# A change to a kernel

A Trainium2 kernel in raw Bass. Each change is traced through the code before it is run; then its result is given, and at the end why.

## The inputs

From the reference program:

~~~python
kernel_name = 'mk_dlrm_tower_d1_rec_r8_2dd2ba'
~~~

The reference program's inputs, by name, type and shape:

~~~text
dense_ctx: float32 [512, 16]
ids: int32 [512, 32]
tbl_0: float32 [1000, 16]
tbl_1: float32 [1250, 16]
tbl_2: float32 [125000, 16]
tbl_3: float32 [1000, 16]
tbl_4: float32 [1000, 16]
tbl_5: float32 [1000, 16]
tbl_6: float32 [1000, 16]
tbl_7: float32 [125000, 16]
tbl_8: float32 [1000, 16]
tbl_9: float32 [12500, 16]
tbl_10: float32 [12500, 16]
tbl_11: float32 [12500, 16]
tbl_12: float32 [1000, 16]
tbl_13: float32 [1000, 16]
tbl_14: float32 [1250, 16]
tbl_15: float32 [125000, 16]
tbl_16: float32 [1250, 16]
tbl_17: float32 [1250, 16]
tbl_18: float32 [1000, 16]
tbl_19: float32 [12500, 16]
tbl_20: float32 [125000, 16]
tbl_21: float32 [12500, 16]
tbl_22: float32 [1250, 16]
tbl_23: float32 [125000, 16]
tbl_24: float32 [125000, 16]
tbl_25: float32 [125000, 16]
tbl_26: float32 [1000, 16]
tbl_27: float32 [1000, 16]
tbl_28: float32 [1250, 16]
tbl_29: float32 [1000, 16]
tbl_30: float32 [1000, 16]
tbl_31: float32 [1250, 16]
W_top1: float32 [208, 512]
b_top1: float32 [512]
W_top2: float32 [512, 256]
b_top2: float32 [256]
W_top3: float32 [256, 1]
L0_rec_W0: float32 [32, 32, 64]
L0_rec_W1: float32 [32, 64, 64]
L0_rec_W2: float32 [32, 64, 64]
~~~

## The kernel

This version passes the check below. Parts that the changes do not touch are left out, as marked.

~~~python
from contextlib import ExitStack
import concourse.bass as bass
from concourse import mybir
B, M, D, K = 512, 32, 16, 64
P = 128
NCH = B // P
GRP = 512
PAIR = 2 * GRP
COLS = P * D
NT0 = M // 2 // 4 + 1
NQ = NT0 - 1
NT = M * K // P
# ... lines 13 to 25 stand in the diff
        self.x0, self.split, self.turn = x0, split, turn
# ... lines 27 to 33 stand in the diff
                if self.by_pool(ph, t):
# ... lines 35 to 41 stand in the diff
        return self.vector[ph, t] + (not self.by_pool(ph, t))
    def pool_after(self, ph, t):
# ... lines 44 to 80 stand in the diff
    ALU, ACT, AX = mybir.AluOpType, mybir.ActivationFunctionType, mybir.AxisListType
    ctx = ExitStack()
    with ctx:
        def sb(name, shape, dt=f32):
            return ctx.enter_context(nc.sbuf_tensor(name, shape, dt))
        def ps(name, shape, dt=f32):
            return ctx.enter_context(nc.psum_tensor(name, shape, dt))
        def sem(name):
            return ctx.enter_context(nc.semaphore(name))
        x0_dram = nc.dram_tensor("x0_dram", (NCH, 2, M, PAIR), f32, kind="Internal").ap()
        x0b = sb("x0b", [P, 2, NT, PAIR])
        w1_sb = sb("w1_sb", [P, NT, K])
        w2_sb = sb("w2_sb", [P, NT, K])
        w0_sb = sb("w0_sb", [P, NT0, K])
# ... lines 95 to 101 stand in the diff
        x0_t = sb("x0_t", [P, 2, COLS // P // 4 * K])
        ident_f = sb("ident_f", [P, P])
        x_pool = sb("x_pool", [P, 2, PAIR])
        z_v = sb("z_v", [P, RING_V, PAIR])
        z_g = sb("z_g", [P, RING_G, PAIR])
        z_a = sb("z_a", [P, RING_A, PAIR])
        x3 = sb("x3", [P, PAIR])
        features = sb("features", [P, 2, B])
        wt1_b = sb("wt1_b", [P, H1])
        b1_sb = sb("b1_sb", [P, H1 // P])
        b2_sb = sb("b2_sb", [P, H2 // P])
        raw = z_g[:, 0, 0:M * D].rearrange("p (q j d) -> p q j d", q=2, d=D)
        rows_first = z_a[:, 0, 0:M * D].rearrange("p (h j d) -> p h j d", h=2, d=D)
        base_sb = z_g[:, 1, 0:M].bitcast(i32)
        base_first_sb = z_g[:, 1, M:M + M // 2].bitcast(i32)
        early = x0b[:, 1, :, :].rearrange("p t c -> p (t c)")
        w0_all = early[0:M, 0:M * K]
        w0_all_t = early[0:M, M * K:2 * M * K]
# ... lines 120 to 125 stand in the diff
        wt3 = late[:, 4096:4098]
        h1 = late[:, 5120:5120 + H1 // P * B].rearrange("p (t c) -> p t c", c=B)
        h2 = late[:, 7168:7168 + H2 // P * B].rearrange("p (t c) -> p t c", c=B)
        y_sb = late[:, 8192:8192 + P]
        acc = ps("acc", [P, 2, GRP])
# ... lines 131 to 137 stand in the diff
        part0_done, rest1_done, part1_done = sem("part0_done"), sem("rest1_done"), sem("part1_done")
        split_done = sem("split_done")
        turn_done, parts_t_done = sem("turn_done"), sem("parts_t_done")
        x0_turned, x0_copied, ident_done = sem("x0_turned"), sem("x0_copied"), sem("ident_done")
        x0_stored = [sem(f"x0_stored_{p}") for p in range(2)]
        x0b_in = [[sem(f"x0b_in_{p}_{g}") for g in range(NG)] for p in range(2)]
        q_ready = sem("q_ready")
        z_v_made, z_g_made, z_a_made = sem("z_v_made"), sem("z_g_made"), sem("z_a_made")
        z_v_free, z_g_free, z_a_free = sem("z_v_free"), sem("z_g_free"), sem("z_a_free")
        x_ps_done = [sem(f"x_ps_done_{p}") for p in range(2)]
        acts_out = [sem(f"acts_out_{p}") for p in range(2)]
        acts_free = [sem(f"acts_free_{p}") for p in range(2)]
        gathered_first = [sem(f"gathered_first_{i}") for i in range(3)]
        ids_first_ready, ids_all_ready = sem("ids_first_ready"), sem("ids_all_ready")
        top_b_in = sem("top_b_in")
        shifted_a, shifted_v = sem("shifted_a"), sem("shifted_v")
        split_first = [sem(f"split_first_{p}") for p in range(2)]
        turn_first = [sem(f"turn_first_{p}") for p in range(2)]
        parts_t_a = [sem(f"parts_t_a_{p}") for p in range(2)]
# ... lines 157 to 168 stand in the diff
            return rows_first[p * K:(p + 1) * K, h, js, :].rearrange("p j d -> p d j")
        def layer0_z(n, first):
            return z_v[:, n % RING_V, :] if first else z_a[:, n % RING_A, :]
        def all_gathered(c):
            return 16 * M * c
        def steps_at(hooks, ph, t):
            for at, step in hooks:
                if at == (ph, t):
# ... lines 177 to 179 left out
        def _(sp):
            def load(c, p, g):
                for first, (lo, hi) in BANDS:
# ... lines 183 to 199 stand in the diff
                    .then_inc(ids_in, 16)
# ... lines 201 to 219 stand in the diff
            sp.wait_ge(y_done, 1)
            sp.dma_start(out.rearrange("(c b) o -> c (o b)", b=P), y_sb[0:P:P // NCH, :]).then_inc(y_out, 16)
# ... lines 222 to 277 stand in the diff
            act.dma_start(w0_sb[:, 0:NT0 - 1, :], w0_mh.rearrange("(t p) k -> p t k", p=P)).then_inc(w0_in, 16)
            act.dma_start(w0_add, w0_hm.rearrange("(t p) k -> p t k", p=P)).then_inc(w0_in, 16)
            act.dma_start(w0_all, w0.rearrange("m h k -> m (h k)")).then_inc(w0_in, 16)
            act.dma_start(w0_all_t, w0_t.rearrange("m h k -> m (h k)")).then_inc(w0_in, 16)
            act.dma_start(w0_twice, w0_diag).then_inc(w0_in, 16)
            for w_sb, w, loaded in ((w1_sb, w1, w1_in), (w2_sb, w2, w2_in)):
                for quarter, first in enumerate((NT, 0, 0, NT)):
                    half = w[first * K:(first + NT) * K, :].rearrange("(t q h) k -> q h t k", q=2, h=M)
                    act.dma_start(w_sb[quarter * M:(quarter + 1) * M, :, :], half[quarter % 2]).then_inc(loaded, 16)
            act.wait_ge(zero_done, 4)
            act.dma_start(wt1_b[0:K + D, :], w_top1[P:3 * K + D, :]).then_inc(top_b_in, 16)
            act.dma_start(features[K:K + D, 1, :], dense_t).then_inc(top_b_in, 16)
            act.dma_start(b1_sb[:, :], b_top1).then_inc(consts_in, 16)
            act.dma_start(b2_sb[:, :], b_top2).then_inc(consts_in, 16)
            def part0(lo=0, hi=M):
                act.activation(parts[:, :, 0, lo:hi], rows[:, lo:hi, :].rearrange("p m d -> p d m"),
                               ACT.Copy).then_inc(part0_done, 1)
            def part1(lo=0, hi=M):
                act.activation(parts[:, :, 1, lo:hi], rows[:, lo:hi, :].rearrange("p m d -> p d m"),
                               ACT.Copy).then_inc(part1_done, 1)
            def turn(c):
                act.wait_ge(turn_done, c)
                for p in range(2):
                    act.activation(parts_t[:, p * PAIR:(p + 1) * PAIR].rearrange("p (d b) -> p d b", b=K),
                                   turned.rearrange("p (d q b) -> p q d b", q=2, b=K)[:, p, :, :],
                                   ACT.Copy).then_inc(parts_t_done, 1)
            def store_first(p):
                act.wait_ge(x0_turned, p + 1)
                act.activation(x0_t[:, p, :].rearrange("p (h k b) -> p h k b", h=2, b=K),
                               x0_first_ps(p).rearrange("p (k h b) -> p h k b", k=2, b=K), ACT.Copy)\
                    .then_inc(x0_copied, 1)
                act.wait_ge(x0_copied, p + 1)
                for h in range(2):
                    act.dma_start(x0_dram[0, p, h * M // 2:(h + 1) * M // 2, :].rearrange("m (d n) -> (m d) n", n=P),
                                  x0_t[:, p, h * P:(h + 1) * P]).then_inc(x0_stored[p], 16)
            def store_x0(c):
                for p in range(2):
                    act.wait_ge(x0_stored[p], 16 * (c + 1))
                act.wait_ge(x0_turned, c + 2)
                act.activation(x0_t[:, :, :].rearrange("p q (k b) -> p q k b", b=K),
                               q_ps[:, 0:GRP].rearrange("p (k q b) -> p q k b", q=2, b=K), ACT.Copy)\
# ... lines 319 to 357 stand in the diff
                act.wait_ge(gathered_first[step], 16 * (hi - lo))
                act.activation(rows_first[mine, 0, js, :], raw[0:K, p, js, :], ACT.Copy).then_inc(shifted_a, 1)
                act.wait_ge(shifted_a, step + 1)
                act.wait_ge(shifted_v, step + 1)
                for k, made in ((0, part0_done), (1, part1_done)):
                    if k == 1:
                        act.wait_ge(rest1_done, step + 1)
                    for h in range(2):
                        last = act.activation(first_part(k, p, h, js), rest_first(p, h, js), ACT.Copy)
                    last.then_inc(made, 1)
            for i in range(2):
                first_parts(i, 0, *STEPS[i:i + 2])
                if i == 0:
                    store_first(0)
# ... lines 372 to 417 stand in the diff
                act.activation(h1[:, n, :], x_ps[:, n // 2, (n % 2) * GRP:(n % 2 + 1) * GRP], ACT.Relu,
                               bias=b1_sb[:, n:n + 1]).then_inc(mlp_act, 1)
            for n in range(H2 // P):
                act.wait_ge(mlp_mm, H1 // P + n + 1)
                act.activation(h2[:, n, :], q_ps[:, n * GRP:(n + 1) * GRP], ACT.Relu,
                               bias=b2_sb[:, n:n + 1]).then_inc(mlp_act, 1)
            act.wait_ge(mlp_mm, (H1 + H2) // P + 1)
            act.activation(y_sb, acc[:, 0, 0:P], ACT.Copy).then_inc(y_done, 1)
        @block.vector
        def _(dve):
            dve.wait_ge(ids_in, 48)
            dve.tensor_tensor(ids_first[:, :, :], ids_first[:, :, :],
                              base_first_sb.rearrange("p (o j) -> p o j", o=1).to_broadcast([P, 2, M // 2]),
# ... lines 431 to 436 stand in the diff
            dve.memset(features[K:P, 1, :], 0.0).then_inc(zero_done, 1)
            dve.wait_ge(ids_all_in, 32)
            dve.tensor_tensor(ids_all[:, :, :], ids_all[:, :, :],
                              base_sb.rearrange("p (o f) -> p o f", o=1).to_broadcast([P, NCH, M]),
                              ALU.add).then_inc(ids_all_ready, 1)
            for p in range(2):
                dve.sem_inc(acts_free[p], 1)
# ... lines 444 to 458 left out
            dve.sem_inc(w0_ready, 1)
# ... lines 460 to 469 left out
            def sums(layer, p, c):
                n = 3 * c + layer
# ... lines 472 to 479 stand in the diff
                def shift():
                    dve.wait_ge(gathered_first[step], 16 * (hi - lo))
                    dve.tensor_copy(rows_first[mine, 1, js, :], raw[K:P, p, js, :]).then_inc(shifted_v, 1)
                def rest1():
                    dve.wait_ge(part0_done, step + 1)
                    for h in range(2):
                        last = dve.tensor_tensor(rows_first[mine, h, js, :], rows_first[mine, h, js, :],
                                                 first_part(0, p, h, js).rearrange("p d j -> p j d"), ALU.subtract)
                    last.then_inc(rest1_done, 1)
                def rest2():
                    dve.wait_ge(part1_done, step + 1)
                    for h in range(2):
                        last = dve.tensor_tensor(first_part(2, p, h, js), rest_first(p, h, js),
                                                 first_part(1, p, h, js), ALU.subtract)
                    if hi == M // 2:
                        last.then_inc(split_first[p], 1)
                return [shift, rest1, rest2]
            def half_x(layer, p):
                for half in range(2):
                    made = dve.tensor_scalar(x_ps[half * K:(half + 1) * K, p, GRP:PAIR], acc[K:P, p, :], 0.0,
# ... lines 500 to 506 stand in the diff
                else:
                    hooks.append((SUM_BEFORE, lambda: sums(2, 1, c - 1)))
                if not last:
                    hooks += [(count.split[0], lambda: split1(c + 4)),
                              (count.split[1], lambda: split2(c + 4).then_inc(split_done, 1))]
                for ph in count.phases:
                    layer, p = ph
                    for t in range(NT):
                        steps_at(hooks, ph, t)
                        if count.by_pool(ph, t):
                            continue
                        k = count.vector[ph, t]
                        if t == 0 and first and (layer - 1, p) in SHARED[1:]:
                            dve.wait_ge(z_v_free, RING_V + count.vector_after((layer - 1, p), NT - 1))
                            half_x(layer - 1, p)
# ... lines 522 to 529 stand in the diff
                for step in first_rests(i, 0, *STEPS[i:i + 2]):
# ... lines 531 to 542 stand in the diff
            pe.wait_ge(consts_in, 48)
            pe.wait_ge(zero_done, 2)
            ident = spread_sb[:, NT0, :]
            pe.sem_inc(z_v_free, RING_V)
            pe.sem_inc(z_g_free, RING_G)
            pe.sem_inc(z_a_free, RING_A)
            def turn_parts(c):
                pe.wait_ge(split_done, c)
                pe.wait_ge(x0_copied, c + 2)
                for d in range(D):
                    last = pe.transpose(turned[:, d * P:(d + 1) * P],
                                        parts[:, d, :, :].rearrange("p k m -> p (k m)"), ident)
                last.then_inc(turn_done, 1)
# ... lines 556 to 561 stand in the diff
                    last = pe.transpose(turned[:, col:col + K], parts[mine, d, :, :].rearrange("p k m -> p (k m)"),
                                        ident[mine, mine])
                    if d == D - 1 or p == 0 and d == D // 2 - 1:
                        last.then_inc(turn_first[p], 1)
            def spread_to(dst, j, p):
                for n in range(2):
                    cols = slice(p * PAIR + n * GRP, p * PAIR + (n + 1) * GRP)
                    last = pe.matmul(dst[:, n * GRP:(n + 1) * GRP], spread_sb[:, j, :], parts_t[:, cols],
                                     start=True, stop=True)
                return last
            def turn_x0_first(p):
# ... lines 573 to 575 left out
                for k in range(2):
                    last = pe.transpose(x0_first_ps(p)[:, k * P:(k + 1) * P],
                                        raw[:, p, :, :].rearrange("p j d -> p (j d)")[:, k:2 * P:2], ident_f[:, :])
                last.then_inc(x0_turned, 1)
            def turn_x0(c):
                pe.wait_ge(gathered, all_gathered(c))
                for k in range(4):
# ... lines 583 to 588 stand in the diff
                                     start=start, stop=stop)
                return last
            def layer0_steps(c, p):
                def first():
                    if p == 0:
# ... lines 594 to 600 stand in the diff
                    pe.wait_ge(acts_out[p], 3 * c + 1 if p else 3 * c)
                def tile(t):
                    n = p * NT0 + t
                    pe.wait_ge(z_a_made, c * AN + n + 1)
                    if t + 2 < NT0:
# ... lines 606 to 614 stand in the diff
                    hooks += zip(count.l0_pair0, layer0_steps(c + 1, 0))
                for ph in count.phases:
                    layer, p = ph
                    w = (w1_sb, w2_sb)[layer - 1]
# ... lines 619 to 632 stand in the diff
            for _ in range(WARM):
                pe.matmul(acc[:, 0, 0:P], ident, ident, start=True, stop=True)
            turn_x0_first(0)
# ... lines 636 to 655 stand in the diff
            pe.wait_ge(top_b_in, 32)
            for p in range(2):
                pe.wait_ge(acts_free[p], 3 * NCH)
            for n in range(H1 // P):
                pe.matmul(hidden1(n), wt1_a[:, n * P:(n + 1) * P], features[:, 0, :], start=True, stop=False)
            for cols in (slice(0, B - P), slice(B - P, B)):
                if cols.stop == B:
                    for p in range(2):
                        pe.wait_ge(acts_free[p], 3 * NCH + 1)
                for n in range(H1 // P):
                    last = pe.matmul(hidden1(n)[:, cols], wt1_b[:, n * P:(n + 1) * P], features[:, 1, cols],
                                     start=False, stop=cols.stop == B)
                    if cols.stop == B:
                        last.then_inc(mlp_mm, 1)
            for t in range(H1 // P):
                pe.wait_ge(mlp_act, t + 1)
                for n in range(H2 // P):
                    last = pe.matmul(q_ps[:, n * GRP:(n + 1) * GRP], wt2[:, t, n * P:(n + 1) * P], h1[:, t, :],
                                     start=(t == 0), stop=(t == H1 // P - 1))
                    if t == H1 // P - 1:
                        last.then_inc(mlp_mm, 1)
            pe.wait_ge(acts_out[0], 3 * NCH)
            for t in range(H2 // P):
                pe.wait_ge(mlp_act, H1 // P + t + 1)
                for c in range(NCH):
                    last = pe.matmul(acc[c * P // NCH:c * P // NCH + 1, 0, 0:P], wt3[:, t:t + 1],
                                     h2[:, t, c * P:(c + 1) * P], start=(t == 0), stop=(t == H2 // P - 1))
            last.then_inc(mlp_mm, 1)
def kernel(**inputs):
# ... lines 685 to 690 left out
    def give(name, a):
        a = np.ascontiguousarray(a)
        arrays[name] = a
        return nc.dram_tensor(name, a.shape, mybir.dt.from_np(a.dtype), kind="ExternalInput").ap()
# ... lines 695 to 703 left out
    args = [
# ... lines 705 to 722 left out
        nc.dram_tensor("y", (B, 1), mybir.dt.float32, kind="ExternalOutput").ap(),
# ... lines 724 to 727 left out
~~~

## The check

Each version is built for the chip and then run in the instruction-level simulator with its race detector on. The run must end, and the outputs must be finite and agree with the reference within bounds. A version can fail by a data race, a semaphore race, a deadlock, NaN or inf, wrong values, a read of memory that it has not written, or a refusal by the build. The simulator fills memory that was never written with NaN and refuses most reads of bytes that still belong to an earlier tile.

## Change 1, to the kernel above

~~~diff
--- before.py
+++ after.py
@@ -13,13 +13,13 @@
 TG = 2
 BANDS = ((0, (M, P - M)), (NT, (0, M)), (NT, (P - M, P)))
 NG = NT // TG
-AHEAD = 2
+SPREAD_V = 6
 H1, H2 = 512, 256
 RING_V = 5
 RING_G = 2
 RING_A = 2
 class Plan:
-    def __init__(self, phases, pool_tiles, gathers, l0_pair1, x0, split, turn, l0_pair0, sums):
+    def __init__(self, before, phases, pool_tiles, gathers, l0_pair1, x0, split, turn, l0_pair0, sums):
         self.phases, self.pool_tiles = phases, pool_tiles
         self.gathers = gathers
         self.l0_pair1 = l0_pair1
@@ -27,7 +27,7 @@
         self.l0_pair0 = l0_pair0
         self.sums = sums
         self.vector, self.pool = {}, {}
-        v = g = 0
+        v, g = before.ends if before else (0, 0)
         for ph in phases:
             for t in range(NT):
                 self.vector[ph, t], self.pool[ph, t] = v, g
@@ -35,7 +35,8 @@
                     g += 1
                 else:
                     v += 1
-        self.vector_total, self.pool_total = v, g
+            assert not self.by_pool(ph, NT - 1)
+        self.ends = v, g
     def by_pool(self, ph, t):
         return t in self.pool_tiles[ph]
     def vector_after(self, ph, t):
@@ -44,37 +45,40 @@
         return self.pool[ph, t] + self.by_pool(ph, t)
 SHARED = [(0, 0), (1, 0), (1, 1)]
 WARM = 28
+GATHERS_FIRST = M
 STEPS = (0, 11, M // 2)
-GATHERS_BEFORE = (8, 7)
-BODY = Plan(phases=[(1, 0), (1, 1), (2, 0), (2, 1)],
-            pool_tiles={(1, 0): (10, 13), (1, 1): (4, 7, 10, 11), (2, 0): (0, 2, 6, 9, 11, 13), (2, 1): (7, 13)},
-            gathers={(1, 0): (11, 5), (1, 1): (1, 0, 0, 0), (2, 0): (0, 0, 0, 0, 0, 0)},
-            l0_pair1=[((1, 0), 1), ((1, 0), 2), ((1, 0), 2), ((1, 0), 7), ((1, 0), 8), ((1, 0), 8)],
-            x0=((1, 1), 4), split=[((1, 1), 13), ((1, 1), 15)], turn=((2, 0), 4),
-            l0_pair0=[((2, 1), 2), ((2, 1), 4), ((2, 1), 4), ((2, 1), 6), ((2, 1), 7), ((2, 1), 9)],
-            sums={((1, 0), 6): (0, 0), ((1, 1), 1): (0, 1), ((1, 1), 10): (1, 0), ((2, 0), 8): (1, 1), ((2, 1), 7): (2, 0)})
-FIRST = Plan(phases=[(1, 0), (2, 0), (1, 1), (2, 1)],
-             pool_tiles={(1, 0): (11,), (2, 0): (6, 9, 12, 14), (1, 1): (1, 2, 5, 7, 10, 12, 13), (2, 1): (7, 13)},
-             gathers={(1, 0): (0,), (2, 0): (10, 5, 2, 0), (1, 1): (0, 0, 0, 0, 0, 0, 0)},
-             l0_pair1=[((1, 0), 8), ((1, 0), 9), ((1, 0), 10), ((1, 0), 10), ((2, 0), 0), ((2, 0), 0)],
-             x0=((2, 0), 14), split=[((1, 1), 0), ((1, 1), 1)], turn=((1, 1), 2),
-             l0_pair0=[((1, 1), 12), ((1, 1), 14), ((2, 1), 0), ((2, 1), 0), ((2, 1), 4), ((2, 1), 4)],
-             sums={((1, 0), 8): (0, 0), ((2, 0), 9): (0, 1), ((2, 0), 4): (1, 0), ((2, 1), 11): (1, 1), ((1, 1), 4): (2, 0)})
-PAIR1_SPLIT, PAIR1_X0, PAIR1_TURN = [((1, 0), 2), ((1, 0), 3), ((1, 0), 4)], ((1, 0), 2), ((1, 0), 5)
-LAST = Plan(phases=[(1, 0), (1, 1), (2, 0), (2, 1)],
+FIRST = Plan(None, phases=[(1, 0), (2, 0), (1, 1), (2, 1)],
+             pool_tiles={(1, 0): (), (2, 0): (), (1, 1): (3, 5, 8, 10, 13), (2, 1): (2, 4, 7, 9, 12)},
+             gathers={(1, 1): (0, 0, 0, 0, 0), (2, 1): (0, 0, 0, 0, 0)},
+             l0_pair1=[((2, 0), 5), ((2, 0), 6), ((2, 0), 7), ((2, 0), 9), ((2, 0), 11), ((2, 0), 13)],
+             x0=((1, 1), 1), split=[((1, 1), 3), ((1, 1), 6)], turn=((1, 1), 9),
+             l0_pair0=[((2, 1), 0), ((2, 1), 0), ((2, 1), 0), ((2, 1), 3), ((2, 1), 5), ((2, 1), 7)],
+             sums={((2, 0), 0): (0, 0), ((2, 0), 8): (1, 0), ((1, 1), 2): (0, 1), ((1, 1), 4): (2, 0), ((2, 1), 6): (1, 1)})
+SPREAD_LATER = [(i, ((1, 0), i // 2 - 2)) for i in range(6, 2 * (NT - SPREAD_V))]
+PAIR1_X0, PAIR1_SPLIT, PAIR1_TURN = ((1, 0), 4), [((1, 0), 8), ((1, 0), 15), ((2, 0), 1)], ((2, 0), 3)
+SECOND = Plan(FIRST, phases=[(1, 0), (1, 1), (2, 0), (2, 1)],
+              pool_tiles={(1, 0): (7, 13), (1, 1): (6, 12), (2, 0): (1, 3, 6, 8, 11, 13), (2, 1): (3, 8, 13)},
+              gathers={(1, 0): (14, 5), (1, 1): (8, 5), (2, 0): (0, 0, 0, 0, 0, 0), (2, 1): (6, 6, 6)},
+              l0_pair1=[((1, 0), 1), ((1, 0), 2), ((1, 0), 2), ((1, 0), 7), ((1, 0), 8), ((1, 0), 8)],
+              x0=((2, 0), 0), split=[((2, 0), 3), ((2, 0), 6)], turn=((2, 0), 9),
+              l0_pair0=[((2, 1), 2), ((2, 1), 4), ((2, 1), 4), ((2, 1), 6), ((2, 1), 7), ((2, 1), 9)],
+              sums={((1, 0), 6): (0, 0), ((1, 1), 1): (0, 1), ((1, 1), 10): (1, 0), ((2, 0), 10): (1, 1), ((2, 1), 7): (2, 0)})
+THIRD = Plan(SECOND, phases=[(1, 0), (1, 1), (2, 0), (2, 1)],
+             pool_tiles={(1, 0): (10, 13), (1, 1): (4, 7, 10, 13), (2, 0): (1, 4, 6, 9, 11, 13), (2, 1): (4, 7, 10, 13)},
+             gathers={(1, 0): (9, 5), (1, 1): (0, 0, 0, 0), (2, 0): (0, 0, 0, 0, 0, 0), (2, 1): (0, 0, 0, 0)},
+             l0_pair1=[((1, 0), 1), ((1, 0), 2), ((1, 0), 2), ((1, 0), 7), ((1, 0), 8), ((1, 0), 8)],
+             x0=((1, 1), 15), split=[((2, 0), 3), ((2, 0), 6)], turn=((2, 0), 9),
+             l0_pair0=[((2, 1), 2), ((2, 1), 4), ((2, 1), 4), ((2, 1), 6), ((2, 1), 7), ((2, 1), 9)],
+             sums={((1, 0), 6): (0, 0), ((1, 1), 1): (0, 1), ((1, 1), 10): (1, 0), ((2, 0), 8): (1, 1), ((2, 1), 7): (2, 0)})
+LAST = Plan(THIRD, phases=[(1, 0), (1, 1), (2, 0), (2, 1)],
             pool_tiles={(1, 0): (4, 7, 12), (1, 1): (2, 5, 8, 11), (2, 0): (2, 3, 8, 11, 12), (2, 1): (3, 6, 10, 13, 14)},
-            gathers=None,
+            gathers={},
             l0_pair1=[((1, 0), 1), ((1, 0), 3), ((1, 0), 4), ((1, 0), 5), ((1, 0), 9), ((1, 0), 10)],
             x0=None, split=[], turn=None, l0_pair0=[],
             sums={((1, 0), 6): (0, 0), ((1, 1), 3): (0, 1), ((1, 1), 8): (1, 0), ((2, 0), 15): (1, 1), ((2, 1), 11): (2, 0)})
+PLANS = [FIRST, SECOND, THIRD, LAST]
 SUM_BEFORE = ((1, 0), 4)
-VN, GN = BODY.vector_total, BODY.pool_total
 AN = 2 * NT0
-assert VN % RING_V == 0 and GN % RING_G == 0 and AN % RING_A == 0
-assert (FIRST.vector_total, FIRST.pool_total) == (VN, GN)
-assert FIRST.phases[3] == BODY.phases[3] and FIRST.pool_tiles[2, 1] == BODY.pool_tiles[2, 1]
-assert sum(sum(g) for g in FIRST.gathers.values()) == sum(sum(g) for g in BODY.gathers.values()) \
-    == M - sum(GATHERS_BEFORE)
 def cin_tower(nc, ids, table, base, base_first, spread, w0, w0_t, w0_diag, w0_mh, w0_hm, w1, w2, w_top1, b_top1,
               w_top2, b_top2, w_top3, dense_t, out):
     f32, bf16, i32 = mybir.dt.float32, mybir.dt.bfloat16, mybir.dt.int32
@@ -95,7 +99,6 @@
         spread_sb = sb("spread_sb", [P, NT0 + 1, P], bf16)
         ids_all = sb("ids_all", [P, NCH, M], i32)
         ids_first = sb("ids_first", [P, 2, M // 2], i32)
-        ids_sb = sb("ids_sb", [P, M], i32)
         rows = sb("rows", [P, M, D])
         parts = sb("parts", [P, D, 4, M], bf16)
         parts_t = sb("parts_t", [P, COLS], bf16)
@@ -120,6 +123,7 @@
         w0_sum = early[0:M, 2 * M * K:2 * M * K + K]
         w0_twice = early[0:M, 2 * M * K + K:2 * M * K + 2 * K]
         w0_add = early[:, 2 * M * K + 2 * K:2 * M * K + 2 * K + (NT0 - 1) * K].rearrange("p (t k) -> p t k", k=K)
+        select = x0b[:, 1, NT - TG, :].bitcast(bf16).rearrange("p (t j) -> p t j", j=P)
         late = x0b[:, 0, :, :].rearrange("p t c -> p (t c)")
         wt1_a = late[:, 0:H1]
         wt2 = late[:, 3072:4096].rearrange("p (t n) -> p t n", n=H2)
@@ -131,7 +135,7 @@
         x_ps = ps("x_ps", [P, 2, PAIR])
         q_ps = ps("q_ps", [P, PAIR])
         turned = q_ps[:, :].bitcast(bf16)
-        ids_in, ids_all_in, ids_ready = sem("ids_in"), sem("ids_all_in"), sem("ids_ready")
+        ids_in, ids_all_in = sem("ids_in"), sem("ids_all_in")
         consts_in, w0_in, w1_in, w2_in, top_in = (sem(n) for n in ("consts_in", "w0_in", "w1_in", "w2_in", "top_in"))
         zero_done, w0_step, w0_ready = sem("zero_done"), sem("w0_step"), sem("w0_ready")
         gathered = sem("gathered")
@@ -157,12 +161,19 @@
         parts_t_first = sem("parts_t_first")
         x_ps_half = sem("x_ps_half")
         mlp_mm, mlp_act, y_done, y_out = sem("mlp_mm"), sem("mlp_act"), sem("y_done"), sem("y_out")
-        sp_step, pool_step = sem("sp_step"), sem("pool_step")
+        select_done, x0b_spread_v, x0b_spread_a = sem("select_done"), sem("x0b_spread_v"), sem("x0b_spread_a")
         def q_buffer(pair, j):
             return q_ps[:, :] if j % 2 == 1 else x_ps[:, pair, :]
-        first_q = [x_ps[:, 0, :], q_ps[:, :], x_ps[:, 1, :], x_ps[:, 0, :], q_ps[:, :]]
+        first_q = [x_ps[:, 0, :], q_ps[:, :], x_ps[:, 0, :], q_ps[:, :], x_ps[:, 0, :]]
         def x0_first_ps(p):
-            return acc[:, 1, 0:2 * P] if p == 0 else q_ps[:, 0:2 * P]
+            return acc[:, 1, 0:2 * P]
+        def first_tile(i, by_act):
+            t, half = divmod(2 * SPREAD_V * by_act + i, 2)
+            cols = slice(half * GRP, (half + 1) * GRP)
+            made = slice(i % 2 * GRP, (i % 2 + 1) * GRP)
+            return t, half, x0b[:, 0, t, cols], q_ps[:, made] if by_act else x_ps[:, 1, made]
+        def x0b_loaded(c):
+            return 16 * len(BANDS) * (c + 1)
         def first_part(k, p, h, js):
             return parts[p * K:(p + 1) * K, :, k, h * M // 2 + js.start:h * M // 2 + js.stop]
         def rest_first(p, h, js):
@@ -183,17 +194,6 @@
                     src = x0_dram[c, p, first + TG * g:first + TG * (g + 1), :].rearrange("(o m) n -> o (m n)", o=1)
                     sp.dma_start(x0b[lo:hi, p, TG * g:TG * (g + 1), :].rearrange("p t n -> p (t n)"),
                                  src.to_broadcast([hi - lo, TG * PAIR])).then_inc(x0b_in[p][g], 16)
-            def x0_round_trip(c):
-                for p in range(2):
-                    sp.wait_ge(x0_stored[p], 16 * (c + 2))
-                    sp.sem_inc(sp_step, 1)
-                    for g in range(NG):
-                        at = (2, p), TG * g + TG - 1
-                        sp.wait_ge(z_v_made, (c - 1) * VN + max(FIRST.vector_after(*at), BODY.vector_after(*at)))
-                        sp.sem_inc(sp_step, 1)
-                        sp.wait_ge(z_g_made, (c - 1) * GN + max(FIRST.pool_after(*at), BODY.pool_after(*at)))
-                        sp.sem_inc(sp_step, 1)
-                        load(c, p, g)
             for h in range(2):
                 sp.dma_start(ids_first[h * K:(h + 1) * K, :, :],
                              ids[0:P, h * M // 2:(h + 1) * M // 2].rearrange("(q b) j -> b q j", q=2))\
@@ -201,19 +201,25 @@
             sp.dma_start(base_first_sb, base_first).then_inc(ids_in, 16)
             sp.dma_start(ids_all[:, :, :], ids.rearrange("(c p) f -> p c f", p=P)).then_inc(ids_all_in, 16)
             sp.dma_start(base_sb, base).then_inc(ids_all_in, 16)
-            sp.wait_ge(x0_stored[0], 32)
-            for i in range(2 * NG):
-                p, g = divmod(i, NG)
-                if i == NG:
-                    sp.wait_ge(x0_stored[1], 32)
-                    sp.wait_ge(w0_ready, 1)
-                if i >= AHEAD:
-                    sp.wait_ge(x0b_in[(i - AHEAD) // NG][(i - AHEAD) % NG], 16 * len(BANDS))
-                load(0, p, g)
-            with sp.Fori(0, NCH - 1) as c:
-                x0_round_trip(c + 1)
-            sp.wait_ge(z_v_made, (NCH - 1) * VN + LAST.vector_after((2, 0), NT - 1))
-            sp.wait_ge(z_g_made, (NCH - 1) * GN + LAST.pool_after((2, 0), NT - 1))
+            sp.wait_ge(w0_ready, 1)
+            sp.wait_ge(x0_stored[1], 32)
+            for g in range(NG):
+                if g == NG - 1:
+                    sp.wait_ge(x0b_spread_v, 2 * SPREAD_V)
+                    sp.wait_ge(x0b_spread_a, 2 * (NT - SPREAD_V))
+                load(0, 1, g)
+            for c in range(1, NCH):
+                used = PLANS[c - 1]
+                for p in range(2):
+                    sp.wait_ge(x0_stored[p], 16 * (c + 2))
+                    for g in range(NG):
+                        at = (2, p), TG * g + TG - 1
+                        sp.wait_ge(z_v_made, used.vector_after(*at))
+                        if used.pool_after(*at):
+                            sp.wait_ge(z_g_made, used.pool_after(*at))
+                        load(c, p, g)
+            sp.wait_ge(z_v_made, LAST.vector_after((2, 0), NT - 1))
+            sp.wait_ge(z_g_made, LAST.pool_after((2, 0), NT - 1))
             sp.dma_start(wt1_a, w_top1[0:P, :]).then_inc(top_in, 16)
             sp.dma_start(wt2, w_top2.rearrange("(t p) n -> p t n", p=P)).then_inc(top_in, 16)
             sp.dma_start(wt3, w_top3).then_inc(top_in, 16)
@@ -222,56 +228,42 @@
             sp.wait_ge(y_out, 16)
         @block.gpsimd
         def _(pool):
-            def start_gathers(c):
-                if isinstance(c, int):
-                    pool.wait_ge(ids_all_ready, 1)
-                else:
-                    pool.wait_ge(gathered, all_gathered(c - 1))
-                pool.tensor_copy(ids_sb[:, :], ids_all[:, bass.ds(c, 1), :].rearrange("p c f -> p (c f)"))\
-                    .then_inc(ids_ready, 1)
-                pool.wait_ge(ids_ready, c)
-                pool.sem_inc(pool_step, 1)
-                if not isinstance(c, int):
+            def gather(c, f):
+                if f == 0 and c > 1:
                     pool.wait_ge(split_done, c - 1)
-                    pool.sem_inc(pool_step, 1)
-            def gather(f):
                 pool.indirect_dma_start(rows[:, f, :], None, table,
-                                        bass.IndirectOffsetOnAxis(ids_sb[:, f:f + 1], 0)).then_inc(gathered, 16)
-            def phase(ph, c, count, field, gathers=None):
+                                        bass.IndirectOffsetOnAxis(ids_all[:, c, f:f + 1], 0)).then_inc(gathered, 16)
+            def phase(ph, c, gathered_so_far):
                 layer, p = ph
-                for n, t in enumerate(count.pool_tiles[ph]):
-                    for _ in range(gathers[n] if gathers else 0):
-                        gather(field)
-                        field += 1
+                plan = PLANS[c]
+                for n, t in enumerate(plan.pool_tiles[ph]):
+                    for _ in range(plan.gathers[ph][n] if plan.gathers else 0):
+                        if gathered_so_far < (NCH - 1) * M:
+                            gather(1 + gathered_so_far // M, gathered_so_far % M)
+                            gathered_so_far += 1
                     if n == 0:
                         pool.wait_ge(acts_out[p], 3 * c + layer + p)
-                    pool.wait_ge(x0b_in[p][t // TG], 16 * len(BANDS) * (c + 1))
-                    k = count.pool[ph, t]
-                    pool.wait_ge(z_g_free, c * GN + k + 1)
+                    pool.wait_ge(x0b_in[p][t // TG], x0b_loaded(c))
+                    k = plan.pool[ph, t]
+                    pool.wait_ge(z_g_free, k + 1)
                     pool.tensor_tensor(z_g[:, k % RING_G, :], x_pool[:, p, :], x0b[:, p, t, :],
                                        ALU.mult).then_inc(z_g_made, 1)
-                return field
-            def from_layer1(c, count, field):
-                for ph in count.phases[:3]:
-                    field = phase(ph, c, count, field, count.gathers and count.gathers[ph])
+                return gathered_so_far
             pool.wait_ge(ids_first_ready, 1)
             for p in range(2):
                 for j in range(M // 2):
                     pool.indirect_dma_start(raw[:, p, j, :], None, table,
                                             bass.IndirectOffsetOnAxis(ids_first[:, p, j:j + 1], 0))\
                         .then_inc(gathered_first[2 if p else int(j >= STEPS[1])], 16)
-            start_gathers(1)
-            for f in range(sum(GATHERS_BEFORE)):
-                gather(f)
+            pool.wait_ge(ids_all_ready, 1)
+            for f in range(GATHERS_FIRST):
+                gather(1, f)
             pool.wait_ge(split_first[1], 1)
-            from_layer1(0, FIRST, sum(GATHERS_BEFORE))
-            with pool.Fori(1, NCH - 1) as c:
-                start_gathers(c + 1)
-                field = phase((2, 1), c - 1, BODY, 0, GATHERS_BEFORE)
-                from_layer1(c, BODY, field)
-            phase((2, 1), NCH - 2, BODY, 0)
-            from_layer1(NCH - 1, LAST, 0)
-            phase((2, 1), NCH - 1, LAST, 0)
+            so_far = GATHERS_FIRST
+            for c in range(NCH):
+                for ph in PLANS[c].phases:
+                    so_far = phase(ph, c, so_far)
+            assert so_far == (NCH - 1) * M
         @block.scalar
         def _(act):
             act.dma_start(spread_sb[:, :, :], spread.rearrange("t k p -> k t p")).then_inc(consts_in, 16)
@@ -319,39 +311,47 @@
                     .then_inc(x0_copied, 1)
                 act.wait_ge(x0_copied, c + 2)
                 for p in range(2):
-                    act.dma_start(x0_dram[bass.ds(c, 1), p, :, :].rearrange("c m (d n) -> (c m d) n", n=4 * K),
+                    act.dma_start(x0_dram[c, p, :, :].rearrange("m (d n) -> (m d) n", n=4 * K),
                                   x0_t[:, p, :]).then_inc(x0_stored[p], 16)
             def squares(c, p, tiles=range(NT0)):
-                first = isinstance(c, int) and (c, p) == (0, 0)
+                first = (c, p) == (0, 0)
                 for t in tiles:
                     n = p * NT0 + t
                     if not first:
                         act.wait_ge(z_a_free, c * AN + n + 1)
                     act.wait_ge(q_ready, (c * 2 + p) * NT0 + t + 1)
                     act.activation(layer0_z(n, first), first_q[t] if first else q_buffer(p, t), ACT.Square).then_inc(z_a_made, 1)
-            def evict(layer, p, c, count=None):
+            def relu(dst, p, half, groups=(0, 1)):
+                for grp in groups:
+                    last = act.activation(dst[half * K:(half + 1) * K, grp * GRP:(grp + 1) * GRP],
+                                          acc[grp * K:(grp + 1) * K, p, :], ACT.Relu)
+                return last
+            def evict_x(layer, p, c):
                 if layer == 0:
                     act.wait_ge(z_a_free, RING_A + c * AN + (p + 1) * NT0)
                 else:
-                    act.wait_ge(z_v_free, RING_V + c * VN + count.vector_after((layer, p), NT - 1))
-                def relu(dst, half, groups=(0, 1)):
-                    for grp in groups:
-                        last = act.activation(dst[half * K:(half + 1) * K, grp * GRP:(grp + 1) * GRP],
-                                              acc[grp * K:(grp + 1) * K, p, :], ACT.Relu)
-                    return last
-                if isinstance(c, int) and c == 0 and (layer, p) in SHARED:
-                    relu(x_ps[:, p, :], 0, [0])
-                    relu(x_ps[:, p, :], 1, [0]).then_inc(x_ps_done[p], 1)
+                    act.wait_ge(z_v_free, RING_V + PLANS[c].vector_after((layer, p), NT - 1))
+                if layer == 2:
+                    act.wait_ge(acts_free[p], 3 * c + layer + 1)
+                    relu(x3, p, p).then_inc(acts_out[p], 1)
+                else:
+                    shared = c == 0 and (layer, p) in SHARED
+                    relu(x_ps[:, p, :], p, 0, [0] if shared else (0, 1))
+                    relu(x_ps[:, p, :], p, 1, [0] if shared else (0, 1)).then_inc(x_ps_done[p], 1)
+            def copy_x(layer, p, c):
+                if c == 0 and (layer, p) in SHARED:
                     act.wait_ge(x_ps_half, SHARED.index((layer, p)) + 1)
-                elif layer < 2:
-                    relu(x_ps[:, p, :], 0)
-                    relu(x_ps[:, p, :], 1).then_inc(x_ps_done[p], 1)
                 act.wait_ge(acts_free[p], 3 * c + layer + 1)
+                relu(x_pool[:, p, :], p, 0)
+                relu(x_pool[:, p, :], p, 1).then_inc(acts_out[p], 1)
+            def evict(layer, p, c):
+                evict_x(layer, p, c)
                 if layer < 2:
-                    relu(x_pool[:, p, :], 0)
-                    relu(x_pool[:, p, :], 1).then_inc(acts_out[p], 1)
-                else:
-                    relu(x3, p).then_inc(acts_out[p], 1)
+                    copy_x(layer, p, c)
+            def copy_first(i):
+                t, half, dst, src = first_tile(i, True)
+                act.wait_ge(x0b_spread_a, i + 1)
+                act.activation(dst, src, ACT.Copy).then_inc(x0b_in[0][t // TG], 12)
             act.sem_inc(acts_out[1], 1)
             def first_parts(step, p, lo, hi):
                 mine, js = slice(p * K, (p + 1) * K), slice(lo, hi)
@@ -372,46 +372,51 @@
             act.wait_ge(turn_first[0], 1)
             act.activation(parts_t[:, 0:GRP], turned[:, 0:GRP], ACT.Copy).then_inc(parts_t_a[0], 1)
             squares(0, 0)
-            evict(0, 0, 0)
-            store_first(1)
+            for i in range(2):
+                copy_first(i)
+            evict_x(0, 0, 0)
+            act.sem_inc(acts_out[0], 1)
+            for i in range(2, 2 * (NT - SPREAD_V)):
+                if i == 12:
+                    store_first(1)
+                copy_first(i)
             first_parts(2, 1, 0, M // 2)
-            act.wait_ge(turn_first[1], 1)
-            act.activation(parts_t[:, PAIR:COLS], turned[:, 0:PAIR], ACT.Copy).then_inc(parts_t_a[1], 1)
             def next_split(c):
                 act.wait_ge(gathered, all_gathered(c + 1))
                 part0()
                 act.wait_ge(rest1_done, c + 4)
                 part1()
-            def chunk(c, count, last):
+            def chunk(c):
+                last = c == NCH - 1
                 squares(c, 1)
                 evict(0, 1, c)
-                evict(1, 0, c, count)
+                evict(1, 0, c)
+                evict(1, 1, c)
                 if not last:
                     store_x0(c + 1)
                     next_split(c)
-                evict(1, 1, c, count)
-                if not last:
                     turn(c + 1)
-                evict(2, 0, c, count)
+                evict(2, 0, c)
                 if not last:
                     squares(c + 1, 0)
                     evict(0, 0, c + 1)
-                evict(2, 1, c, count)
+                evict(2, 1, c)
+            act.wait_ge(acts_free[0], 2)
+            evict(1, 0, 0)
+            act.wait_ge(turn_first[1], 1)
+            act.activation(parts_t[:, PAIR:COLS], turned[:, 0:PAIR], ACT.Copy).then_inc(parts_t_a[1], 1)
             squares(0, 1)
-            evict(1, 0, 0, FIRST)
             evict(0, 1, 0)
+            evict(2, 0, 0)
             store_x0(1)
             next_split(0)
-            evict(2, 0, 0, FIRST)
             turn(1)
-            squares(1, 0, range(3))
-            evict(1, 1, 0, FIRST)
-            squares(1, 0, range(3, NT0))
+            evict(1, 1, 0)
+            squares(1, 0)
             evict(0, 0, 1)
-            evict(2, 1, 0, FIRST)
-            with act.Fori(1, NCH - 1) as c:
-                chunk(c, BODY, False)
-            chunk(NCH - 1, LAST, True)
+            evict(2, 1, 0)
+            for c in range(1, NCH):
+                chunk(c)
             act.wait_ge(consts_in, 48)
             for n in range(H1 // P):
                 act.wait_ge(mlp_mm, n + 1)
@@ -431,6 +436,10 @@
                               ALU.add).then_inc(ids_first_ready, 1)
             dve.wait_ge(consts_in, 16)
             dve.tensor_copy(ident_f[:, :], spread_sb[:, NT0, :]).then_inc(ident_done, 1)
+            fields = spread_sb[:, NQ, 0:M].rearrange("p (t o) -> p t o", o=1)
+            dve.tensor_copy(select[:, :, M:P - M], fields[:, 0:NT, :].to_broadcast([P, NT, P - 2 * M]))
+            dve.tensor_copy(select[:, :, 0:M], fields[:, NT:M, :].to_broadcast([P, NT, M]))
+            dve.tensor_copy(select[:, :, P - M:P], fields[:, NT:M, :].to_broadcast([P, NT, M])).then_inc(select_done, 1)
             dve.memset(parts[:, :, 3, :], 0.0).then_inc(zero_done, 1)
             dve.memset(w0_sb[:, NQ, :], 0.0).then_inc(zero_done, 1)
             dve.memset(wt1_b[K:P, :], 0.0).then_inc(zero_done, 1)
@@ -472,8 +481,11 @@
                 dve.wait_ge(acts_out[p], n + 1 + p)
                 half = slice(K, P) if layer == 1 else slice(0, K)
                 src = x3[p * K:(p + 1) * K, :] if layer == 2 else x_pool[half, p, :]
+                if (c, layer, p) == (0, 0, 0):
+                    dve.wait_ge(x_ps_done[p], 1)
+                    src = x_ps[half, p, :]
                 src = src.rearrange("p (d b) -> p b d", b=K)
-                dst = features[half, layer // 2, bass.ds(c * P + p * K, K)]
+                dst = features[half, layer // 2, c * P + p * K:c * P + (p + 1) * K]
                 dve.tensor_reduce(dst, src, AX.X, ALU.add).then_inc(acts_free[p], 1)
             def first_rests(step, p, lo, hi):
                 mine, js = slice(p * K, (p + 1) * K), slice(lo, hi)
@@ -500,7 +512,8 @@
                                              None, ALU.max)
                 made.then_inc(x_ps_half, 1)
                 dve.wait_ge(x_ps_half, SHARED.index((layer, p)) + 1)
-            def chunk(c, count, first, last):
+            def chunk(c):
+                count, first, last = PLANS[c], c == 0, c == NCH - 1
                 hooks = [(at, lambda lp=lp: sums(*lp, c)) for at, lp in count.sums.items()]
                 if first:
                     hooks += zip(PAIR1_SPLIT, first_rests(2, 1, 0, M // 2))
@@ -522,8 +535,8 @@
                         if t == 0:
                             dve.wait_ge(x_ps_done[p], 2 * c + layer)
                         if count.vector[ph, TG * (t // TG)] == k:
-                            dve.wait_ge(x0b_in[p][t // TG], 16 * len(BANDS) * (c + 1))
-                        dve.wait_ge(z_v_free, c * VN + k + 1)
+                            dve.wait_ge(x0b_in[p][t // TG], x0b_loaded(c))
+                        dve.wait_ge(z_v_free, k + 1)
                         dve.tensor_tensor(z_v[:, k % RING_V, :], x_ps[:, p, :], x0b[:, p, t, :],
                                           ALU.mult).then_inc(z_v_made, 1)
             for i in range(2):
@@ -531,12 +544,14 @@
                     step()
             dve.wait_ge(turn_first[0], 2)
             dve.tensor_copy(parts_t[:, GRP:PAIR], turned[:, PAIR:PAIR + GRP]).then_inc(parts_t_first, 1)
+            for i in range(2 * SPREAD_V):
+                t, half, dst, src = first_tile(i, False)
+                dve.wait_ge(x0b_spread_v, i + 1)
+                dve.tensor_copy(dst, src).then_inc(x0b_in[0][t // TG], 12)
             dve.wait_ge(z_a_free, RING_A + NT0)
             half_x(0, 0)
-            chunk(0, FIRST, True, False)
-            with dve.Fori(1, NCH - 1) as c:
-                chunk(c, BODY, False, False)
-            chunk(NCH - 1, LAST, False, True)
+            for c in range(NCH):
+                chunk(c)
             sums(2, 1, NCH - 1)
         @block.tensor
         def _(pe):
@@ -556,6 +571,8 @@
             def turn_first_pair(p):
                 mine = slice(p * K, (p + 1) * K)
                 pe.wait_ge(split_first[p], 1)
+                if p:
+                    pe.wait_ge(x0b_in[0][NG - 1], x0b_loaded(0))
                 pe.wait_ge(x0_copied, p + 1)
                 for d in range(D):
                     col = d * K + (PAIR - GRP) * (p == 0 and d >= D // 2)
@@ -583,6 +600,13 @@
                     last = pe.transpose(q_ps[:, k * P:(k + 1) * P], rows[:, :, :].rearrange("p m d -> p (m d)")[:, k:GRP:4],
                                         ident_f[:, :])
                 last.then_inc(x0_turned, 1)
+            def spread_first(i, by_act):
+                t, half, dst, made = first_tile(i, by_act)
+                if i >= 2:
+                    before, before_half = first_tile(i - 2, by_act)[:2]
+                    pe.wait_ge(x0b_in[0][before // TG], 12 * (2 * (before % TG) + before_half + 1))
+                pe.matmul(made, select[:, t, :], parts_t[:, half * GRP:(half + 1) * GRP], start=True, stop=True)\
+                    .then_inc(x0b_spread_a if by_act else x0b_spread_v, 1)
             def multiply(w, z, p, start, stop):
                 for grp in range(2):
                     last = pe.matmul(acc[grp * K:(grp + 1) * K, p, :], w, z[:, grp * GRP:(grp + 1) * GRP],
@@ -594,7 +618,7 @@
                         pe.wait_ge(parts_t_done, 2 * c)
                     else:
                         pe.wait_ge(z_a_made, c * AN + NT0)
-                        if isinstance(c, int) and c == 0:
+                        if c == 0:
                             pe.wait_ge(parts_t_a[1], 1)
                     for j in range(2):
                         spread_to(q_buffer(p, j), j, p).then_inc(q_ready, 1)
@@ -606,9 +630,11 @@
                         spread_to(q_buffer(p, t + 2), t + 2, p).then_inc(q_ready, 1)
                     multiply(w0_sb[:, t, :], layer0_z(n, False), p, t == 0, t == NT0 - 1).then_inc(z_a_free, 1)
                 return [first] + [lambda t=t: tile(t) for t in range(NT0)]
-            def chunk(c, count, last):
+            def chunk(c):
+                count, last = PLANS[c], c == NCH - 1
                 hooks = list(zip(count.l0_pair1, layer0_steps(c, 1)))
-                if count is FIRST:
+                if c == 0:
+                    hooks += [(at, lambda i=i: spread_first(i, True)) for i, at in SPREAD_LATER]
                     hooks += [(PAIR1_X0, lambda: turn_x0_first(1)), (PAIR1_TURN, lambda: turn_first_pair(1))]
                 if not last:
                     hooks += [(count.x0, lambda: turn_x0(c + 1)), (count.turn, lambda: turn_parts(c + 1))]
@@ -619,14 +645,18 @@
                     for t in range(NT):
                         steps_at(hooks, ph, t)
                         if t == 0:
-                            pe.wait_ge(acts_out[p], 3 * c + layer + p)
+                            if (c, layer, p) == (0, 1, 0):
+                                pe.wait_ge(x_ps_done[p], 1)
+                                pe.wait_ge(x_ps_half, 1)
+                            else:
+                                pe.wait_ge(acts_out[p], 3 * c + layer + p)
                         if count.by_pool(ph, t):
                             k = count.pool[ph, t]
-                            pe.wait_ge(z_g_made, c * GN + k + 1)
+                            pe.wait_ge(z_g_made, k + 1)
                             z, used = z_g[:, k % RING_G, :], z_g_free
                         else:
                             k = count.vector[ph, t]
-                            pe.wait_ge(z_v_made, c * VN + k + 1)
+                            pe.wait_ge(z_v_made, k + 1)
                             z, used = z_v[:, k % RING_V, :], z_v_free
                         multiply(w[:, t, :], z, p, t == 0, t == NT - 1).then_inc(used, 1)
             pe.wait_ge(gathered_first[0], 16 * STEPS[1])
@@ -636,20 +666,28 @@
             turn_first_pair(0)
             pe.wait_ge(parts_t_a[0], 1)
             pe.wait_ge(parts_t_first, 1)
-            for j in range(3):
+            for j in range(2):
                 spread_to(first_q[j], j, 0).then_inc(q_ready, 1)
+            pe.wait_ge(select_done, 1)
             pe.wait_ge(w0_ready, 1)
             for t in range(NT0):
                 pe.wait_ge(z_a_made, t + 1)
-                if t + 3 < NT0:
-                    spread_to(first_q[t + 3], t + 3, 0).then_inc(q_ready, 1)
+                if t + 2 < NT0:
+                    spread_to(first_q[t + 2], t + 2, 0).then_inc(q_ready, 1)
                 multiply(w0_sb[:, t, :], layer0_z(t, True), 0, t == 0, t == NT0 - 1).then_inc(z_a_free, 1)
+                if t == NT0 - 1:
+                    for i in range(2):
+                        spread_first(i, True)
+                for i in range(2 * t, 2 * t + 2):
+                    spread_first(i, False)
+            for i in range(2 * NT0, 2 * SPREAD_V):
+                spread_first(i, False)
+            for i in range(2, 6):
+                spread_first(i, True)
             pe.wait_ge(w1_in, 64)
             pe.wait_ge(w2_in, 64)
-            chunk(0, FIRST, False)
-            with pe.Fori(1, NCH - 1) as c:
-                chunk(c, BODY, False)
-            chunk(NCH - 1, LAST, True)
+            for c in range(NCH):
+                chunk(c)
             def hidden1(n):
                 return x_ps[:, n // 2, (n % 2) * GRP:(n % 2 + 1) * GRP]
             pe.wait_ge(top_in, 48)
~~~

### Trace

1. Hunks in order:
   - `SPREAD_V = 6` replaces `AHEAD`. `Plan` chains its counts through `before.ends`. There are four plans: FIRST, SECOND, THIRD and LAST.
   - `ids_sb` goes, and gathers read `ids_all[:, c, f]`.
   - `select` is a bf16 view of `x0b[:, 1, 14, :]`.
   - `first_q` uses `x_ps[:, 0]` and `q_ps` only, and `x0_first_ps` is always `acc[:, 1, 0:256]`.
   - New semaphores: `select_done`, `x0b_spread_v`, `x0b_spread_a`.
   - SP no longer loads chunk 0 pair 0, and its loops are unrolled. Pool runs a flat gather schedule.
   - ACT splits `evict` and adds `copy_first` with increments of 12 on `x0b_in[0]`. DVE builds `select`, copies tiles 0..5, and takes sum (0,0) from `x_ps`.
   - PE gains `spread_first` and new waits for phase (1,0).

2. Select and its bytes. M=32, NT=16, NT0=5, PAIR=1024, TG=2, NG=8. One tile of 1024 fp32 is 2048 bf16, which is 16 x 128 and matches `(t j)`. `early` ends at 4096+128+256=4480 columns and `select` starts at 14336, so they are disjoint. `BANDS` put field t on partitions 32..95 and field 16+t on 0..31 and 96..127. The three copies fill columns 32:96 from `fields[0:NT]` and the other two bands from `fields[NT:M]`, which agrees. That `spread_sb[:, NQ, 0:M]` selects field m is input data in left-out lines. It fits the 5th layer-0 tile, the squares, but is not shown.

3. Does a load overwrite `select` too soon? Group 7 of pair 1 waits `x0b_spread_v` 12 and `x0b_spread_a` 20. These are all 12 and 20 matmuls reading it. Groups 0..6 wait `w0_ready`. Closed.

4. Counts on `x0b_in[0][g]`. Tiles 0..5 (groups 0..2) are DVE's and tiles 6..15 (groups 3..7) are ACT's, so each group has one incrementer. Four copies of 12 give 48, and `x0b_loaded(0)` is 16*3=48. The chunk 1 load adds 48, giving 96. It is issued only after `x0_stored[0]` reaches 48 and `z_v_made` passes (2,0), past every wait for 48. The PE wait at i=2 is 12*(0+0+1)=12; at i=11 the prior is i=9, tile 4 half 1, giving 24; at ACT i=19 the prior is 17, tile 14 half 1, giving 24. All are reached in order.

5. Is 12 on an engine instruction legal, and may a DMA use the semaphore afterwards? The Trainium skill's main page says compute semaphores go by 1, and its "DMA: Bandwidth & Descriptors" page asks for a dedicated semaphore that is 0 at first DMA use. Here it is 48, a multiple of 16, with no DMA in flight, and the final waits take the full sum. The builder's response to 12 is not shown. This stays a residual risk, not a finding.

6. PSUM reuse. DVE spreads alternate the two banks of `x_ps[:, 1]`, and i waits for copy i-2. ACT spreads alternate the two banks of `q_ps`. Spread 0 follows `z_a_made` 5, so square 3 has read `q_ps`. `first_q` avoids `x_ps[:, 1]`. `turn_first_pair(1)` writes `q_ps` after `x0b_in[0][7]` 48, the last ACT copy. DVE copies 10 and 11 precede `half_x` on its in-order queue, and PE waits `x_ps_half` 1 before `x_ps[:, 1]` is rewritten. ACT and DVE read `acc` bank 0 at partitions 0..63 and 64..127, different quadrants. Closed.

7. `acc[:, 1]` for X0. `store_first(0)` reads it before `x0_copied` 1, awaited by `turn_first_pair(0)`. The second transpose is at (1,0),4. ACT's read gives `x0_copied` 2, awaited at (2,0),3, before layer 0 pair 1 multiplies at (2,0),6. Closed.

8. Deadlock in phase (1,0)? PE issues ACT spreads 6,7 at t=1, 12,13 at t=4, 14,15 at t=5, and 18,19 at t=7. ACT calls `store_first(1)` before copy 12, needing `x0_turned` 2. Hooks at t=4 run spreads 12,13 (copies 10,11 suffice), then `turn_x0_first(1)`, so spread 14 at t=5 can get copy 12. DVE tile 8 needs copies 4..7 and tile 14 needs copies 16..19, all spread by t=7 from z tiles already made. DVE `shift` at 8 waits only for gathers. `rest1` at 15 waits `part0_done` 3, given after copy 19. No cycle.

9. Handover to (2,0). DVE at t=0 first runs `sums(0,0,0)`: `acts_out[0]` 1 from ACT's `sem_inc`, and `x_ps_done[0]` 1. `acts_free[0]` becomes 2, and ACT then overwrites `x_ps[:, 0]`. DVE's `half_x(1,0)` follows its own read and gives `x_ps_half` 2, which `copy_x` needs. ACT gives `x_ps_done[0]` 2 before needing it. `rest2` at (2,0),1 gives `split_first[1]`, PE turns at 3, ACT fills `parts_t`, and `first()` at 5 waits `parts_t_a[1]`. ACT next runs `squares(0,1)`, `evict(0,1,0)`, `evict(2,0,0)` (`acts_free[0]` 3 from the sum at (2,0),8). Closed.

10. Overlays. `squares(0,0)` fills z_v slots 0..4 although `z_v_free` starts at 5; DVE waits `z_a_free` 7 before its first product. `rows_first` in z_a slot 0 is rewritten by square n=6 after `turn_first[1]`, hence after `rest2`. `raw` in z_g is rewritten by Pool only after `split_first[1]`, which follows `x0_turned` through ACT. Closed.

11. Phases (1,1) and (2,1) of FIRST. X0 turn at (1,1),1 gives `x0_turned` 3; ACT stores and splits; DVE steps at 3 and 6; PE turns at 9; `turn(1)` follows. `evict(1,1,0)` gets `acts_free[1]` 2 from sum (0,1) at (1,1),2, and `x_ps_half` 3 from DVE at (2,1),0. PE's second and third hooks at (2,1),0 need squares, which ACT runs after that evict; nothing there awaits PE's (2,1) tiles. `evict(0,0,1)` needs `acts_free[0]` 4: sum (2,0) at (1,1),4. `evict(2,1,0)` needs 3: sum (1,1) at (2,1),6. Closed.

12. SECOND. Counts entering it: `acts_out[0]` 4 (wait 3+1+0=4) and `x_ps_done[0]` 3 (wait 2+1). Its X0 turn at (2,0),0 matches ACT running both layer-1 evicts before `store_x0(2)`. `evict(1,1,1)` needs `acts_free[1]` 5: sum (2,1,0) at (1,0),4 gives 4, then (0,1) at (1,1),1 gives 5. THIRD's X0 at (1,1),15 precedes ACT's demand. In both, the splits at 3 and 6 precede the turn at 9. Closed.

13. Gathers. 32 come first, then SECOND 14+5+8+5=32, then 18 for chunk 3, then THIRD 9+5=14: total 96=3*32. Each chunk's f=0 waits `split_done` c-1; for chunk 3, `split_done` 2 comes from DVE at (2,0),6, before Pool's (2,1). `gathered` is awaited at full 512 multiples, and the next chunk's gathers cannot start before the split. `gathers={}` is falsy, so LAST never indexes it.

14. Ring and reload counts. `ends` carries cumulative v and g; waits drop `c * VN`. SP waits `used.vector_after` and skips the Pool wait only at zero, FIRST's (2,0), where Pool read nothing. `x_pool[:, 0]` has no layer-0 reader in chunk 0, since sum (0,0) takes `x_ps`; `tensor_reduce` may read PSUM.

15. Arithmetic. Three bf16 parts selected by ones accumulate in fp32, so x0b is rebuilt near fp32, in the same (d b) column order. No finite error appears.

16. Weighing. No failing order or count was found. The riskiest new access is the group 7 load over `select`, closed by the waits for 12 and 20. The remaining doubts are the increment of 12 and the unseen `spread` contents. The forecast is a pass.

Verdict before the run: it passes the check (chance of passing: 84 in 100).

### Result

The version failed with a data race.

~~~text
RaceCondition: Single-core race (core 0)
WRITE(x_ps) without proper synchronization with prior op READ(x_ps) which is DVE instruction #62, but this WRITE is only synchronized with DVE instructions through #61.
Prior Instruction I-1488 : DVE TensorReduce wait:S[x_ps_done_0]>=1 out=[dt.float32@features_set:[[1024, 64], [1, 64]]] in=[dt.float32@x_ps_set:[[2048, 64], [1, 64], [64, 16]]] op=AluOpType.add axis=AxisListType.X  update:S[acts_free_0]++1
Current Instruction I-1490 : DVE TensorScalarPtr wait:S[z_v_free]>=21 out=[dt.float32@x_ps_set+512:[[2048, 64], [1, 512]]] in=[dt.float32@acc_set+65536:[[1024, 64], [1, 512]], 0] op0=AluOpType.max reverse0=False op1=AluOpType.bypass reverse1=False apply_transpose=False is_tensor_scalar_addr=False is_scalar_tensor_tensor=False is_tensor_tensor_scan=False negate_second_output=False 
~~~

## Trying a fix

The prior READ is DVE instruction #62, the `tensor_reduce` of `sums(0, 0, 0)` over `x_ps[half, 0, :]`. The current WRITE, also on DVE, is the first `tensor_scalar` of `half_x(1, 0)`, into columns 512 onwards of the same pair and partitions. Both run at (2, 0), t = 0: the hook first, then the write after `z_v_free` 21 = 5 + 16. That wait covers the products, not the reduce, so DVE is known complete only through #61. Queue order supplies no completion. The line `src = x_ps[half, p, :]` set this off. The initial increment and this sum make `acts_free[0]` 2; ACT waits for that, DVE does not. The repair can wait on it before `half_x`. The call for (1, 1) has no such reader and holds `acts_free[1]` at 2 already, so one line serves both.

~~~diff
--- before.py
+++ after.py
@@ -532,4 +532,5 @@
                         if t == 0 and first and (layer - 1, p) in SHARED[1:]:
                             dve.wait_ge(z_v_free, RING_V + count.vector_after((layer - 1, p), NT - 1))
+                            dve.wait_ge(acts_free[p], layer)
                             half_x(layer - 1, p)
                         if t == 0:
~~~

Both calls come at `layer` 2. For pair 0 the hook at ((2, 0), 0) precedes the wait and gives `acts_free[0]` 2; for pair 1 the sum at ((1, 1), 2) has given `acts_free[1]` 2. All these increments are DVE's own and earlier, so no deadlock arises, and the later ones follow the wait. The reduce is then complete before the write. A later fault behind the first, the increments of 12 included, remains the main risk. Chance of passing: 82 in 100.

The patched version passed the check.

The run confirms the cause: with the wait, the reduce is complete before `half_x(1, 0)` writes, so the patch removes the race that the checker reports. The change stays whole. For pair 1 the wait at 2 is already met by the sum at ((1, 1), 2) and guards no reader of `x_ps`. No other place to mend shows. The patched version was not run on a chip.

## Why change 1 failed

The rule that decides the case comes from the message: for the checker, issue order on Vector does not order its own write after its earlier read. A wait or an explicit drain must. In the passing kernel this sum read `x_pool`, which `half_x` does not write, so the pair did not arise.

On a chip, the VectorE page's model of held instructions applies. The reduce's PSUM input starts in quadrant 0, while `half_x` reads `acc` from partition 64, quadrant 2. It is therefore held until earlier Vector instructions finish. By that model only the checker objects; not run on a chip.

The trace in hindsight. Step 9 met the exact pair and closed it wrongly: "DVE's `half_x(1,0)` follows its own read". That took program order as completion order. The printed code showed the gap: ACT has `act.wait_ge(acts_free[0], 2)` for this same read, while Vector had no such wait. `half_x` itself waits on its own `x_ps_half` before going on, a sign that same-engine order needs a semaphore here.

Step 6 also has "on its in-order queue", for copies 10 and 11, but there PE waits for `x_ps_half` 1, which a later Vector instruction gives. That place is sound, and for a second reason too. The product of tile 4 waits for `x0b_in[0][2]` at 48, which includes both copies, and PE waits for that product before phase (2, 0) rewrites `x_ps[:, 1]`.

Step 16 then ranked the `select` reload as riskiest and omitted this reuse. Its doubt about the increment of 12 is answered for build and simulator by the patched version, which keeps it; on a chip it is not run. The recounts in steps 4, 12 and 13 hold.

To carry over. When a read is moved to a buffer that the same engine soon rewrites, find a semaphore wait or an explicit drain that covers that read's completion before the write, since this checker does not accept Vector queue order. Whether the chip is harmed is a separate question, to be tested against the held-instruction model.
